# A change to a kernel

A Trainium2 kernel in raw Bass. Each change is traced through the code before it is run; then its result is given, and at the end why.

## The inputs

From the reference program:

~~~python
kernel_name = 'mk_gnn_resnorm_d4_gnn_r8_44db38'
~~~

The reference program's inputs, by name, type and shape:

~~~text
x: float32 [6250, 128]
src: int32 [100000]
dst: int32 [100000]
edge_attr_128: float32 [100000, 128]
edge_type_3: int32 [100000]
edge_weight: float32 [100000]
L0_gnn_u: float32 [64, 128]
L0_gnn_W0: float32 [128, 384]
L0_gnn_b0: float32 [128]
L0_gnn_W1: float32 [128, 128]
L0_gnn_b1: float32 [128]
L0_gnn_W2: float32 [128, 128]
L0_gnn_b2: float32 [128]
L0_gnn_g0: float32 [128]
L0_gnn_bt0: float32 [128]
L0_gnn_g1: float32 [128]
L0_gnn_bt1: float32 [128]
L0_gnn_g2: float32 [128]
L0_gnn_bt2: float32 [128]
L1_gnn_W: float32 [128, 128]
L1_gnn_b: float32 [128]
L2_gnn_Wmsg: float32 [3, 256, 128]
L2_gnn_bmsg: float32 [3, 128]
L2_gnn_Wupd: float32 [256, 128]
L2_gnn_bupd: float32 [128]
L2_gnn_gamma: float32 [128]
L2_gnn_beta: float32 [128]
L3_gnn_W: float32 [128, 128]
L3_gnn_b: float32 [128]
L3_gnn_gamma: float32 [128]
L3_gnn_beta: float32 [128]
~~~

## The kernel

This version passes the check below. Parts that the changes do not touch are left out, as marked.

~~~python
from contextlib import ExitStack
import concourse.bass as bass
from concourse import mybir
ALU = mybir.AluOpType
ACT = mybir.ActivationFunctionType
AX_X = mybir.AxisListType.X
F32 = mybir.dt.float32
BF16 = mybir.dt.bfloat16
I32 = mybir.dt.int32
U32 = mybir.dt.uint32
DVE = mybir.EngineType.DVE
PE = mybir.EngineType.PE
SP = mybir.EngineType.SP
P = 128
N = 6250
E = 100000
D = 128
TYPES = 3
# ... lines 19 to 24 left out
CB = 7
ARING = 4
# ... lines 27 to 33 left out
HB = 14
# ... lines 35 to 38 left out
BLK = 4
BLK_SHIFT = 2
MAXB = (E + (BLK - 1) * GROUPS * GROUPS) // BLK
NBLK = MAXB + P
ZSPAN = 2048
TILES = 258
RING = 6
RR = TILES // RING
assert (MAXB + GROUPS * (P - 1)) // P <= TILES and RR * RING == TILES
assert NBLK - ZSPAN <= E // BLK
HALVES = 2 * RR
# ... lines 50 to 52 left out
MIXR = TILES // MIX
assert TILES == MIX * MIXR + RING
SPAN = {1: RING, 2: MIX, 3: RING}
TURNS = {1: RR, 2: MIXR + 1, 3: RR}
BEGUN = {1: 0, 2: RR, 3: RR + MIXR + 1}
# ... lines 58 to 62 left out
P_ONE, P_TYPE, P_W, P_DST, P_SRC, P_TO = 0, 1, 4, 5, 6, 7
ONE = D
ROW_A = D + PAY
ROW_G = D + 6
AW = D + 5
# ... lines 68 to 83 left out
class Chain:
    def __init__(self, eng, sem):
        self.eng, self.sem, self.n, self.at = eng, sem, 0, None
    def mark(self, ins):
        self.n += 1
        ins.then_inc(self.sem, 1)
        return self.n if self.at is None else self.at + (self.n - self.start)
    def last(self):
        return self.n if self.at is None else self.at + (self.n - self.start)
# ... lines 93 to 96 left out
    def enter(self, i, per):
        self.start, self.per, self.at = self.n, per, i * per + self.n
    def leave(self, turns):
        assert self.n - self.start == self.per, (self.n - self.start, self.per)
        self.n = self.start + self.per * turns
        self.at = None
def gnn_kernel(nc, x, src, dst, edge_attr, edge_type, edge_weight, u, W0, b0, W1, b1, W2, b2,
               g0, bt0, g1, bt1, g2, bt2, L1W, L1b, Wmsg, bmsg, Wupd, bupd, gam2, bet2,
               W3, b3, gam3, bet3, out):
    with ExitStack() as ctx:
        def sb(name, shape, dt=F32):
            return ctx.enter_context(nc.sbuf_tensor(name, shape, dt))
# ... lines 109 to 120 left out
        big = sb("big", [P, 2 * GROUPS * D + GROUPS * AW])
        pays_raw = sb("pays_raw", [P, TILES * BLK * PAY])
        ring_raw = sb("ring_raw", [P, ARING * CB * ROW_A])
        hot_raw = sb("hot_raw", [P, RING * BLK * P])
# ... lines 125 to 129 left out
        sums = sums_flat.rearrange("p (g w) -> p g w", w=AW)
# ... lines 131 to 142 left out
        def work(at, n):
            assert at + n <= GROUPS * AW
            return sums_flat[:, at:at + n], at + n
        hot1_f, at = work(0, 2 * GROUPS * HB)
        hot1 = hot1_f.bitcast(BF16).rearrange("p (s k g c) -> p s k g c", s=2, k=2, g=GROUPS)
        hot2_f, at = work(0, 2 * GROUPS * CB)
        hot2 = hot2_f.bitcast(BF16).rearrange("p (s k g c) -> p s k g c", s=2, k=2, g=GROUPS)
        src_hot_f, at = work(2 * GROUPS * HB, CB * P)
        src_hot = src_hot_f[0:GROUPS].bitcast(F16).rearrange("p (s n) -> p s n", s=2)
        next_f, at = work(at, GROUPS)
        next_rows = next_f[0:GROUPS]
        bases_f, at = work(at, 2 * 2 * GROUPS)
        bases = bases_f[0:GROUPS].bitcast(F16).rearrange("p (s k w) -> p s k w", s=2, k=2)
        counts_f, at = work(at, CB * GROUPS)
        counts = counts_f[0:GROUPS].bitcast(F16).rearrange("p (s n) -> p s n", s=2)
        prod_f, at = work(at, CB * 2 * GROUPS)
        prod = prod_f.rearrange("p (j k g) -> p j k g", j=CB, k=2)
        junk_f, at = work(at, CB * P // 2)
        junk = junk_f.bitcast(BF16).rearrange("p (j n) -> p j n", j=CB)
        src_bc_f, at = work(at, ARING * CB * P // 2)
# ... lines 163 to 168 left out
        slot_rows = ring_raw[:, 0:RING * BLK * ROW_A].rearrange("p (s w) -> p s w", s=RING)
        node_rows = ring_raw[:, 0:RING * BLK * ROW_G].rearrange("p (s w) -> p s w", s=RING)
# ... lines 171 to 174 left out
        hots = hot_raw[:, :].rearrange("p (s n) -> p s n", s=RING)
        hots3 = hot_raw[:, :].rearrange("p (s t n) -> p s t n", s=2, t=TYPES)
        own_shares = zr[:, 2:6, :].rearrange("p (t k) d -> p t k d", k=2)
        zeros = hot_raw[:, 0:BLK * BLK * ROW_A]
        lane_ids = sb("lane_ids", [P, P])
        ident = sb("ident", [P, P])
        ident_h = sb("ident_h", [P, P], BF16)
        before = sb("before", [P, P])
# ... lines 183 to 202 left out
        first_b = sb("first_b", [GROUPS, 2, GROUPS])
        heads = sb("heads", [GROUPS, 12])
        heads_i = sb("heads_i", [GROUPS, 2], I32)
        last_b = sb("last_b", [GROUPS, GROUPS + 1], U32)
        zero_idx = sb("zero_idx", [LASTP, LASTB], U32)
        key_bc = pays_raw[:, COLS * PAY:COLS * PAY + ARING * CB * P // 2].bitcast(I16).rearrange(
            "p (s n) -> p s n", s=ARING)
        rank = sb("rank", [P, 2, CB])
        found = sb("found", [P, 2, CB, 2])
        idx_edges = sb("idx_edges", [P, ARING, CB], U32)
        blk_i = sb("blk_i", [P, CB], I32)
        tile_on = B[0:GROUPS, 0:2 * TILES].rearrange("p (k t) -> p k t", k=2)
        tile_f = B[0:1, COLS:COLS + 2 * TILES].rearrange("p (k t) -> p k t", k=2)
        back = sb("back", [P, 2, TILES])
        at_blk = sb("at_blk", [1, 2, TILES], I32)
        at_sum = sb("at_sum", [1, 2, TILES], I32)
        at_x = sb("at_x", [1, TILES], I32)
        at_msg = sb("at_msg", [1, TILES], I32)
        local0 = B[:, 2 * COLS:2 * COLS + TILES]
        away = B[:, 3 * COLS:3 * COLS + 2 * TILES].rearrange("p (k t) -> p k t", k=2)
        to_blk = sb("to_blk", [P, TILES], U32)
        idx_blk = sb("idx_blk", [P, RING], U32)
# ... lines 225 to 231 stand in the diff
        rstd = sb("rstd", [P, GROUPS])
        nmr = sb("nmr", [P, GROUPS])
        rcnt = sb("rcnt", [P, GROUPS])
        ctype = sb("ctype", [P, TYPES, GROUPS])
        dinv = sb("dinv", [P, GROUPS])
        deg = sb("deg", [P, 3, GROUPS])
        wraw = zt[:, 0:6, :]
        wT = sb("wT", [P, 6, D])
        wcat = sb("wcat", [P, 8, D])
        w3 = sb("w3", [P, D])
        cols = sb("cols", [P, 13])
        bc_src = A[0:1, 0:VECTORS * D]
        bc = sb("bc", [P, VECTORS, D])
        bias0 = sb("bias0", [P, 1])
        bn_st = sb("bn_st", [P, NBN, 6])
        bn_mv = sb("bn_mv", [P, 2])
        bn_c = sb("bn_c", [P, 4, 4])
        ps = ctx.enter_context(nc.psum_tensor("ps", [P, 8, 512], F32))
        lanes_turned = ps[0:LCOLS, 6:8, :].rearrange("p b n -> p (b n)").bitcast(BF16)[:, 0:LTURNS * P].rearrange(
            "p (q n) -> p q n", q=LTURNS)
        lane_turn = zr[0:LCOLS, :, :].rearrange("p j d -> p (j d)")[:, 0:LTURNS * P // 2].bitcast(BF16).rearrange(
            "p (q n) -> p q n", q=LTURNS)
        lane_bc = [v[:, :, :].rearrange("p j d -> p (j d)")[:, 0:LANE_SETS * BLK * P // 2].bitcast(BF16).rearrange(
            "p (r n) -> p r n", r=LANE_SETS) for v in (zr, zt)]
        def bank(b, n=512):
            return ps[:, b, 0:n]
# ... lines 258 to 278 left out
        lanes_chain, lanes_ready = sem("lanes_chain"), sem("lanes_ready")
        rows_in = [sem(f"rows_in{r}") for r in range(RING)]
        kept, hot_ready, products, added = sem("kept"), sem("hot_ready"), sem("products"), sem("added")
        cols_ready, shown, src_hots, gathered, staged = (sem(s) for s in (
            "cols_ready", "shown", "src_hots", "gathered", "staged"))
# ... lines 284 to 307 left out
        def tslot(j, base=0):
            return ps[:, base + j // 4, (j % 4) * D:(j % 4 + 1) * D]
        def tslots(base=0):
            return banks(base, STEP * D)
# ... lines 312 to 339 left out
        def _(sp):
# ... lines 341 to 360 left out
            def load_keys(r, a):
                for to, v, n in ((key_bc, key_rows, P), (src_bc, src_rows, P // 2)):
                    sp.dma_start(to[0:n, a, :], v[bass.ds(r * CB, CB), :].rearrange("c n -> (c n)")[None, :].broadcast_to(
# ... lines 364 to 410 left out
            def load_tiles(q):
                table, rows, k = (slots, slot_rows, 0) if q == 0 else (gbuf, node_rows, 1)
                with sp.Fori(0, RR) as i:
                    at = loaded(at_blk, k, i, SP, MAXB)
                    for r in range(RING):
                        sp.wait_ge(products, i * RING + (q * TILES + r + 1))
                        if q < 2:
                            sp.wait_ge(kept, i * RING + (q * TILES + r + 1))
                        sp.dma_start(rows[:, r, :], table[bass.ds(at[r], P), :]).then_inc(rows_in[r], 16)
# ... lines 420 to 422 left out
            for layer in range(1, 4):
                if layer == 2:
# ... lines 425 to 431 left out
                    with sp.Fori(0, MIXR + 1) as i:
                        for r in range(RING):
                            sp.wait_ge(src_hots, i * RING + (TILES - RING + r + 1))
                            sp.sem_inc(issued, 1)
                            sp.dma_start(lane_bc[r // LANE_SETS][:, r % LANE_SETS, :],
                                         lane_rows[bass.ds(i * (MIX * BLK) + r * BLK, BLK), :].rearrange(
                                             "c n -> (c n)")[None, :].broadcast_to([P, BLK * P])).then_inc(rows_in[r], 16)
                    sp.wait_ge(fetched_sent, 16 * MIXR)
                for r in range(RING):
                    sp.wait_ge(sent[r], 16 * (BEGUN[layer] + TURNS[layer]))
                load_tiles(layer)
# ... lines 443 to 454 left out
        def _(pool):
# ... lines 456 to 459 left out
            for k, by in ((0, 64), (1, 1)):
                steps.mark(pool.iota(group_f[:, k, :, :], [[by, GROUPS], [0, HB]], base=0, channel_multiplier=0,
                                     allow_small_or_imprecise_dtypes=True))
            pool.iota(lane_ids[:, :], [[1, P]], base=1, channel_multiplier=0,
                      allow_small_or_imprecise_dtypes=True).then_inc(consts, 1)
            pool.iota(row64[:, :], [[0, 1]], base=0, channel_multiplier=64,
                      allow_small_or_imprecise_dtypes=True).then_inc(consts, 1)
            pool.iota(row128[:, :], [[0, 1]], base=0, channel_multiplier=-P,
                      allow_small_or_imprecise_dtypes=True).then_inc(consts, 1)
            pool.iota(row_t[:, :], [[P, TYPES]], base=1 - P, channel_multiplier=1,
                      allow_small_or_imprecise_dtypes=True).then_inc(consts, 1)
            pool.iota(tile_ids[:, :], [[1, TILES]], base=0, channel_multiplier=0,
# ... lines 472 to 476 left out
            pool.affine_select(out=before[:, :], in_=ones[:, :], pattern=[[1, P]], base=0,
                               channel_multiplier=-1, compare_op=ALU.is_gt, fill=0.0).then_inc(consts, 1)
            pool.affine_select(out=ident[:, :], in_=ones[:, :], pattern=[[-1, P]], base=0,
                               channel_multiplier=1, compare_op=ALU.is_equal, fill=0.0).then_inc(consts, 1)
# ... lines 481 to 485 left out
            for t in range(TYPES):
                pool.tensor_scalar(pay8[:, :, P_TYPE + t], type_i, float(t), None, ALU.is_equal).then_inc(pays_ready, 1)
            pool.tensor_copy(pay8[:, :, P_W], w_f).then_inc(pays_ready, 1)
            pool.tensor_scalar(pay8[:, :, P_DST], dst_i, 1.0, None, ALU.add).then_inc(pays_ready, 1)
            pool.tensor_scalar(pay8[:, :, P_SRC], src_i, 1.0, None, ALU.add).then_inc(pays_ready, 1)
# ... lines 491 to 497 left out
                    bounds_check=NBLK - 1, oob_is_err=False).then_inc(last_zero, 16)
            pool.wait_ge(last_zero, 16 * LASTB)
            pool.sem_inc(issued, 1)
            edges = slots.rearrange("b (k w) -> (b k) w", k=BLK)
            def scatter_edges(i, u, arrived, lanes=(P,) * CB):
                pool.wait_ge(staged_a, i * ARING + (u + 1))
                pool.sem_inc(issued, 1)
                pool.wait_ge(placed, i * ARING + (u + 1))
                pool.sem_inc(issued, 1)
                pool.wait_ge(edge_in[u], arrived)
                pool.sem_inc(issued, 1)
                for j, n in enumerate(lanes):
                    pool.indirect_dma_start(
                        edges, bass.IndirectOffsetOnAxis(idx_edges[0:n, u, j:j + 1], 0),
                        edge_rows[0:n, u, j, :], None).then_inc(scattered[u], 16)
            with pool.Fori(0, ROUNDS - 1) as i:
                for u in range(ARING):
                    scatter_edges(i, u, i * 16 + 16)
            for u in range(ARING - 1):
                scatter_edges(ROUNDS - 1, u, 16 * ROUNDS)
            scatter_edges(ROUNDS - 1, ARING - 1, 16 * ROUNDS + 16, (P,) * LEFT + (TAIL,))
            steps = Chain(pool, lanes_chain)
            key_s = pays_raw[:, :].rearrange("p (t k w) -> p t k w", k=BLK, w=PAY)
# ... lines 521 to 530 stand in the diff
            steps.link(pool.tensor_tensor(away[:, 0, :], away[:, 0, :], key_s[:, :, 0, P_TO], ALU.add))
            pool.tensor_copy(to_blk[:, :], away[:, 0, :]).then_inc(lanes_ready, 1)
            for t, by in ((0, -P), (2, P)):
                part = big[:, 2 * GROUPS * D - TILES * BLK:2 * GROUPS * D].rearrange("p (t k) -> p t k", k=BLK)
                steps.link(pool.tensor_scalar(part, key_s[:, :, :, P_TYPE + t], float(by), None, ALU.mult))
                steps.link(pool.tensor_tensor(lane_f, lane_f, part, ALU.add))
            steps.mark(pool.tensor_copy(fetch_list[:, :, BLK], away[:, 0, RING:MIX * MIXR:MIX]))
            far = key_s[:, RING:MIX * MIXR:MIX]
            steps.mark(pool.tensor_scalar(fetch_g, far[:, :, :, P_TYPE + 2], 2.0, None, ALU.mult))
            steps.link(pool.tensor_scalar(fetch_f, far[:, :, :, P_SRC], float(TYPES), -float(TYPES), ALU.mult, ALU.add))
            steps.link(pool.tensor_tensor(fetch_f, fetch_f, far[:, :, :, P_TYPE + 1], ALU.add))
            steps.link(pool.tensor_tensor(fetch_f, fetch_f, fetch_g, ALU.add))
# ... lines 543 to 549 stand in the diff
                    pool.sem_inc(issued, 1)
                    pool.indirect_dma_start(
                        gbuf, bass.IndirectOffsetOnAxis(idx_blk[:, r:r + 1], 0), node_rows[:, r, :], None,
                        bounds_check=NBLK - 1, oob_is_err=False).then_inc(sent[r], 16)
                def fetch_messages(i, k):
                    if k == 0:
                        pool.wait_ge(fetch_listed, i + 1)
                        pool.sem_inc(issued, 1)
                    pool.indirect_dma_start(
                        fetched_rows[:, k, 0:D], None, msg_rows,
                        bass.IndirectOffsetOnAxis(fetch_idx[:, k:k + 1], 0)).then_inc(fetched, 16)
                def scatter_fetched(i):
                    pool.wait_ge(fetched, i * (16 * BLK) + 16 * BLK)
                    pool.sem_inc(issued, 1)
                    pool.indirect_dma_start(
                        gbuf, bass.IndirectOffsetOnAxis(fetch_idx[:, BLK:BLK + 1], 0),
                        fetched_rows[:, :, :].rearrange("p k w -> p (k w)"), None,
                        bounds_check=NBLK - 1, oob_is_err=False).then_inc(fetched_sent, 16)
                if layer == 2:
                    pool.wait_ge(msgs_out, 16 * STEPS)
                    pool.sem_inc(issued, 1)
                    with pool.Fori(0, MIXR) as i:
                        for r in range(RING):
# ... lines 573 to 578 left out
                else:
                    with pool.Fori(0, RR) as i:
# ... lines 581 to 584 left out
            pool.wait_ge(gathered, RING * (1 + BEGUN[3]))
            pool.memset(sums_flat, 0.0).then_inc(sums_zero2, 1)
            def add_own(i, first, count=2):
# ... lines 588 to 591 left out
                pool.tensor_tensor(b, b, bc[:, 2 + TYPES:3 + TYPES, :].broadcast_to([P, count, D]), ALU.add)
# ... lines 593 to 598 left out
            for i in range(STEPS):
                t = Bt[:, i * STEP:(i + 1) * STEP, :]
                pool.wait_ge(b_normed, (i + 1) * STEP)
                pool.tensor_tensor(t, t, bc[:, 0:1, :].broadcast_to([P, STEP, D]), ALU.mult).then_inc(scaled_b, 1)
                pool.wait_ge(scaled_b, i + 1)
                pool.tensor_tensor(t, t, bc[:, 1:2, :].broadcast_to([P, STEP, D]), ALU.add).then_inc(
# ... lines 605 to 610 left out
        def _(act):
            act.sem_inc(staged, 3)
            act.sem_inc(kept, RING)
            def place_batch(i, u):
# ... lines 615 to 619 left out
                act.copy(counts[:, u % 2, :], counts_of(u % 2)).then_inc(counts_taken, 1)
                if not first_of(i):
                    act.wait_ge(scattered[u], i * (16 * CB))
                act.copy(edge_rows[:, u, :, D:D + P_TO], pay8[:, bass.ds(r * CB, CB), 0:P_TO]).then_inc(staged_a, 1)
            def turn_nodes(i, js):
                for j in js:
                    g = i * STEP + j
                    act.copy(zr[:, j, :], X[:, bass.ds(g, 1), :].rearrange("p a d -> p (a d)")).then_inc(
                        prep_in, 1)
                    act.wait_ge(xt_done, g + 1)
                    act.copy(A[:, bass.ds(g * D, D)], bank(7, D)).then_inc(xt_copied, 1)
            act.wait_ge(keys_t, 2)
            act.copy(src_t, turned_keys(0)).then_inc(src_t_out, 1)
# ... lines 633 to 637 left out
            for k in range(6):
                act.wait_ge(prep_t, k + 1)
                act.copy(wT[:, k, :], bank(7, D)).then_inc(prep_out, 1)
            for k in range(2):
                act.wait_ge(prep_t, 6 + k + 1)
                n = min(4, VECTORS - 4 * k)
                act.copy(bc[:, 4 * k:4 * k + n, :].rearrange("p k d -> p (k d)"), bank(7, n * D)).then_inc(
                    prep_out, 1)
            act.wait_ge(prep_t, 9)
            act.activation(bias0[:, :], ps[:, 7, 0:1], ACT.Identity, bias=cols[:, 1:2]).then_inc(prep_out, 1)
            act.wait_ge(x_in, 32)
            with act.Fori(2, 2 + STEPS) as i:
                for u in range(ARING):
                    place_batch(i, u)
                    turn_nodes(i - 2, range(2 * u, min(2 * u + 2, STEP)))
            with act.Fori(2 + STEPS, ROUNDS) as i:
                for u in range(ARING):
                    place_batch(i, u)
            def keep(q):
                with act.Fori(0, RR) as i:
                    for r in range(RING):
                        act.wait_ge(rows_in[r], i * 16 + (16 * RR * q + 16))
                        if q == 0:
                            act.copy(pays[:, bass.ds(i * RING + r, 1), :].rearrange("p a (k w) -> p (a k) w", k=BLK),
# ... lines 662 to 669 stand in the diff
                    for r in range(RING):
                        act.wait_ge(gathered, i * RING + (RING + base + r + 1))
                        if layer > 1 or not first_of(i):
# ... lines 673 to 679 stand in the diff
                                ins = act.activation(rows[:, j, 0:D], parts[:, j, :], ACT.Copy,
                                                     scale=pays_raw[:, bass.ds(at * (BLK * PAY) + (j * PAY + P_W), 1)])
                        else:
                            ins = act.copy(rows[:, :, 0:D], parts)
                        if layer == 1:
                            ins = act.copy(rows[:, :, D:ROW_G], pays[:, bass.ds(at, 1), :].rearrange(
                                "p a (k w) -> p (a k) w", k=BLK)[:, :, 0:ROW_G - D])
                        ins.then_inc(staged, 1)
                        if layer == 2 and r == 0 and mixed:
                            if not first_of(i):
                                act.wait_ge(fetched_sent, i * 16)
                            act.copy(fetch_idx[:, :], fetch_list[:, bass.ds(i, 1), :].rearrange(
                                "p a k -> p (a k)")).then_inc(fetch_listed, 1)
                if layer == 1:
                    act.wait_ge(turned_lanes, 1)
                    act.copy(lane_turn, lanes_turned).then_inc(lane_rows_made, 1)
                send_tiles(0)
                if layer == 2:
                    with act.Fori(1, 1 + STEPS) as i:
                        send_tiles(i)
                        normalise(X, i - 1, st["g2"]["z"], STEP, x_normed)
                with act.Fori(1 + STEPS if layer == 2 else 1, TURNS[layer] - (layer == 2)) as i:
                    send_tiles(i)
                if layer == 2:
                    send_tiles(MIXR, False)
            keep(0)
            def copy_t(stage, i):
                act.wait_ge(st[stage]["t"], i + 1)
                act.copy(zt_flat, tslots()).then_inc(st[stage]["c"], 1)
            def relu_cols(stage, i, bias):
                for h in range(2):
                    act.wait_ge(st[stage]["m"], i * 2 + (h + 1))
                    act.activation(A[:, bass.ds(i * (2 * HALF) + h * HALF, HALF)], bank(2 + h, HALF),
                                   ACT.Relu, bias=bias).then_inc(st[stage]["r"], 1)
            def bn_sqrt(k):
                act.wait_ge(bnsd_in, k + 1)
                act.activation(bn_c[:, k, 0:1], bn_mv[:, 1:2], ACT.Sqrt, bias=eps_col[:, :]).then_inc(
# ... lines 717 to 727 left out
            def affine_all(stage, k):
                def affine_cols(i):
                    for j in range(STEP):
                        act.activation(zr[:, j, :], A[:, bass.ds((i * STEP + j) * D, D)], ACT.Identity,
                                       bias=bn_c[:, k, 3:4], scale=bn_c[:, k, 2:3]).then_inc(st[stage]["z"], 1)
# ... lines 733 to 738 left out
            def ln_sqrt(k, i=None):
                part = slice(None) if i is None else bass.ds(i * STEP, STEP)
                act.wait_ge(mv_done, sum(MV_COUNT[:k - 1]) + 1 if i is None else i + (sum(MV_COUNT[:k - 1]) + 1))
                act.activation(sd[:, part], mv[:, 1, part], ACT.Sqrt,
                               bias=eps_col[:, :]).then_inc(sd_done, 1)
            def normalise(v, i, ready, count, done):
                act.wait_ge(ready, i * count + count)
                for j in range(STEP):
                    g = i * STEP + j
                    t = v[:, bass.ds(g, 1), :].rearrange("p a d -> p (a d)")
                    act.activation(t, t, ACT.Identity, bias=nmr[:, bass.ds(g, 1)],
# ... lines 750 to 755 left out
            def g2_copy(i):
# ... lines 757 to 759 left out
                act.copy(zt2[:, :, :].rearrange("p j d -> p (j d)"), tslots(4)).then_inc(st["g2"]["c"], 1)
            def g2_operands(i):
                act.wait_ge(f1_scaled, i + 1)
                for j in range(STEP):
                    g = i * STEP + j
                    act.activation(zr2[:, j, :], X[:, bass.ds(g, 1), :].rearrange("p a d -> p (a d)"),
                                   ACT.Identity, bias=nmr[:, bass.ds(g, 1)],
# ... lines 767 to 788 left out
            def own_in(i, first, count=2):
                if not first_of(i):
                    act.wait_ge(st["h2"]["t"], i)
                for k in range(count):
                    ins = act.copy(zr[:, k, :], X[:, bass.ds(first + k, 1), :].rearrange("p a d -> p (a d)"))
                ins.then_inc(st["h2"]["z"], 1)
            def own_t(i, count=2):
# ... lines 796 to 798 left out
                act.copy(zt_flat[:, 0:count * D], bank(4, count * D)).then_inc(st["h2"]["c"], 1)
            def own_scaled(i, first, count=2):
# ... lines 801 to 803 left out
                for k in range(count):
                    for t in range(TYPES):
                        to = At[:, bass.ds(first + k, 1), :].rearrange("p a d -> p (a d)") if t == 0 else own_shares[:, t - 1, k, :]
                        act.activation(to, ps[:, 5 + k, t * D:(t + 1) * D], ACT.Copy,
                                       scale=ctype[:, t, bass.ds(first + k, 1)])
                act.copy(Bt[:, bass.ds(first, count), :],
# ... lines 810 to 841 left out
            with act.Fori(0, STEPS) as i:
                for j in range(Z_CUT, STEP):
                    g = i * STEP + j
                    ins = act.activation(At[:, bass.ds(g, 1), :].rearrange("p a d -> p (a d)"),
                                         X[:, bass.ds(g, 1), :].rearrange("p a d -> p (a d)"), ACT.Identity,
                                         bias=small[:, 1, bass.ds(g, 1)], scale=small[:, 0, bass.ds(g, 1)])
# ... lines 848 to 865 left out
            with act.Fori(0, STEPS) as i:
                for j in range(Y_CUT, STEP):
                    g = i * STEP + j
                    t = X[:, bass.ds(g, 1), :].rearrange("p a d -> p (a d)")
                    act.activation(t, t, ACT.Identity, bias=nmr[:, bass.ds(g, 1)],
                                   scale=rstd[:, bass.ds(g, 1)]).then_inc(y_ready2, 1)
        @block.tensor
        def _(pe):
            pe.sem_inc(products, RING)
            pe.sem_inc(gathered, RING)
# ... lines 876 to 905 left out
            def count_batch(i, u):
                r, s = i * ARING + u, u % 2
                for j in range(CB):
                    ins = pe.matmul(counts_of(s)[:, j * GROUPS:].rearrange("p (n g) -> p n g", g=GROUPS),
                                    hot2[:, s, 0, :, j],
                                    hot2[:, s, 1, :, j][:, None, :].broadcast_to([P, CB - j, GROUPS]),
                                    start=j == 0, stop=j == CB - 1, skip_group_check=True)
                ins.then_inc(counted, 1)
            def look_up(u, j):
                s = u % 2
                to, hot = looked_up(s)[:, j, 0:2 * GROUPS], src_hot[:, s, j * P:(j + 1) * P]
                pe.matmul(to, hot, bases[:, s, 0, :], start=True, stop=False, skip_group_check=True)
                ins = pe.matmul(to, hot, bases[:, s, 1, :], start=False, stop=j == 0, skip_group_check=True)
                if j:
                    ins = pe.matmul(to[:, 0:GROUPS], hot, counts[:, s, (j - 1) * GROUPS:j * GROUPS], start=False,
# ... lines 921 to 942 left out
            for k in range(6):
                if k:
                    pe.wait_ge(prep_out, k)
                pe.transpose(bank(7, D), wraw[:, k, :], ident[:, :]).then_inc(prep_t, 1)
            pe.wait_ge(prep_out, 6)
            for k in range(2):
# ... lines 949 to 951 left out
                pe.matmul(bank(7, n), ones[0:1, :], bc_src[0:1, 4 * k * D:4 * k * D + n],
# ... lines 953 to 956 left out
            with pe.Fori(2, 2 + STEPS) as i:
                for u in range(ARING):
                    look_up_batch(i, u)
                    for j in range(2 * u, min(2 * u + 2, STEP)):
                        pe.wait_ge(prep_in, (i - 2) * STEP + (j + 1))
                        pe.transpose(bank(7, D), zr[:, j, :], ident[:, :]).then_inc(xt_done, 1)
# ... lines 963 to 970 left out
            for k, b in ((0, 5), (1, 1)):
                pe.matmul(bank(b, TILES), row128[0:GROUPS, 0:1].broadcast_to([GROUPS, P]), tile_on[:, k, :],
                          start=True, stop=True)
                pe.matmul(bank(b + 1, TILES), heads[:, 8 + k:9 + k].broadcast_to([GROUPS, P]), tile_on[:, k, :],
                          start=True, stop=True)
                pe.matmul(bank(b + 2, TILES), ones[0:GROUPS, :], tile_on[:, k, :],
                          start=True, stop=True).then_inc(tile_done, 1)
            def reduce(q):
                width = ONE + 1 if q == 0 else AW if q == 1 else D
                def one_round(i, beside=False):
                    for r in range(RING):
                        t = i * RING + r
                        rows = (slot_rows if q == 0 else node_rows)[:, r, :].rearrange("p (k w) -> p k w", k=BLK)
                        pe.wait_ge(hot_ready, t + (q * TILES + 1))
                        pe.wait_ge(added, t + (q * TILES + 1))
                        pe.wait_ge(rows_in[r], i * 16 + (16 * (RR * q + (MIXR + 1) * (q // 2)) + 16))
                        for j in range(BLK):
                            ins = pe.matmul(bank(r % 3, width), hots[:, r, j * P:(j + 1) * P], rows[:, j, 0:width],
                                            start=j == 0, stop=j == BLK - 1)
                        ins.then_inc(products, 1)
                        if beside and r == 0:
                            own_turn(i + 1)
                        if beside and r == RING // 2:
                            own_wide(i + 1)
                if q == 2:
                    with pe.Fori(0, OWN_SETS) as i:
                        one_round(i, True)
                with pe.Fori(OWN_SETS if q == 2 else 0, RR) as i:
                    one_round(i)
            def gather(layer):
                base = BEGUN[layer] * RING
                nodes = X[:, :, :].rearrange("p g d -> p (g d)") if layer == 1 else A
                def show_lanes(i, r):
                    h, k = r // (RING // 2), r % (RING // 2)
                    pe.wait_ge(cols_ready, i * 2 + ((layer // 2) * HALVES + h + 1))
                    for j in range(BLK):
                        ins = pe.matmul(bank(r % 3)[:, j * P:(j + 1) * P],
                                        lane_cols[:, h, k * BLK + j:k * BLK + j + 1].broadcast_to([P, P]),
                                        ident_h[:, :], start=True, stop=True)
                    ins.then_inc(shown, 1)
                def gather_tiles(i, ahead=RING):
                    at = loaded(at_msg if layer == 2 else at_x, None, i, PE, (GROUPS - 1) * D * (TYPES if layer == 2 else 1),
# ... lines 1013 to 1021 stand in the diff
                                                    msgs_flat[:, bass.ds(at[r] + t * D, D)],
                                                    start=t == 0, stop=t == TYPES - 1)
                            else:
                                ins = pe.matmul(to, hots[:, r, j * P:(j + 1) * P], nodes[:, bass.ds(at[r], D)],
                                                start=True, stop=True)
                        ins.then_inc(gathered, 1)
                        if layer != 2 and r < ahead:
                            show_lanes(i + (r + 3) // RING, (r + 3) % RING)
                if layer == 1:
                    pe.wait_ge(lanes_ready, 4)
                    for q in range(LTURNS):
                        ins = pe.transpose(lanes_turned[:, q, :], lanes_t[:, q * LCOLS:(q + 1) * LCOLS], ident_h[:, :])
                    ins.then_inc(turned_lanes, 1)
                if layer != 2:
                    for r in range(3):
                        show_lanes(0, r)
                with pe.Fori(0, TURNS[layer] - 1) as i:
                    gather_tiles(i)
                gather_tiles(TURNS[layer] - 1, RING - 3)
            def own_turn(i, count=2):
                pe.wait_ge(st["h2"]["z"], i + 1)
                if not first_of(i):
                    pe.wait_ge(st["h2"]["c"], i)
                for k in range(count):
                    ins = pe.transpose(bank(4, count * D)[:, k * D:(k + 1) * D], zr[:, k, :], ident[:, :])
                ins.then_inc(st["h2"]["t"], 1)
            def own_wide(i, count=2):
# ... lines 1049 to 1051 left out
                for k in range(count):
                    ins = pe.matmul(bank(5 + k), zt[:, k, :],
# ... lines 1054 to 1056 left out
            def turn(stage, i, operands=zr, base=0):
                for j in range(STEP):
                    pe.wait_ge(st[stage]["z"], i * STEP + (j + 1))
                    ins = pe.transpose(tslot(j, base), operands[:, j, :], ident[:, :])
                ins.then_inc(st[stage]["t"], 1)
            reduce(0)
            def mlp0(i):
                for h in range(2):
                    pe.matmul(bank(2 + h, HALF), wT[:, 0, :],
                              A[:, bass.ds(i * (2 * HALF) + h * HALF, HALF)], start=True, stop=False)
                    pe.matmul(bank(2 + h, HALF), wT[:, 1, :],
# ... lines 1068 to 1076 left out
            for k, stage in ((1, "mlp1"), (2, "mlp2")):
                def sublayer(i):
                    for h in range(2):
                        pe.matmul(bank(2 + h, HALF), wT[:, 2 + k, :],
# ... lines 1081 to 1103 left out
            def g2_wide(i):
                pe.wait_ge(st["g2"]["c"], i + 1)
                for j in range(STEP):
                    pe.wait_ge(st["g2"]["r"], i * STEP + (j + (2 if j == 0 else 1)))
                    pe.matmul(bank(6 + j % 2, TYPES * D), zt2[:, j, :],
# ... lines 1109 to 1153 left out
            def f3(i):
                for h in range(2):
                    pe.matmul(bank(2 + h, HALF), w3[:, :], zt_flat[:, h * HALF:(h + 1) * HALF],
# ... lines 1157 to 1169 left out
        def _(dve):
# ... lines 1171 to 1188 left out
            def hot_pairs(b, s):
                dve.tensor_tensor(hot1[:, s], sg[:, :, None, bass.ds(b * HB, HB)].broadcast_to([P, 2, GROUPS, HB]),
                                  group_e[:, :, :, :], ALU.is_equal).then_inc(hot1_ready, 1)
# ... lines 1192 to 1202 left out
            def ceil_shift(to, to_i, of, up, shift):
                link(dve.tensor_scalar(to, of, float(up), None, ALU.add))
                link(dve.tensor_copy(to_i, to))
                link(dve.tensor_scalar(to_i, to_i, shift, None, ALU.arith_shift_right))
                return dve.tensor_copy(to, to_i)
# ... lines 1208 to 1228 left out
            link(dve.tensor_scalar(blocks_f[:, 2, :], blocks_f[:, 0, :], 0.0, NOWHERE, ALU.is_equal, ALU.mult))
# ... lines 1230 to 1241 left out
            def show(i, u):
                r, s = i * ARING + u, u % 2
                dve.tensor_tensor(hot2[:, s], sg[:, :, None, bass.ds(r * CB, CB)].broadcast_to([P, 2, GROUPS, CB]),
                                  group_e[:, :, :, 0:CB], ALU.is_equal).then_inc(hot2_ready, 1)
                dve.wait_ge(key_in[u], i * 32 + 32)
                dve.tensor_scalar(src_hot[:, s, :], src_bc[0:GROUPS, u, :], row64[0:GROUPS, :], None, ALU.is_equal).then_inc(
# ... lines 1248 to 1250 left out
                for j in range(CB):
                    ins = dve.scalar_tensor_tensor(out=junk[:, j, :], in0=key_bc[:, u, j * P:(j + 1) * P], scalar=key_f[:, bass.ds(r * CB + j, 1)],
                                                   in1=before[:, :], op0=ALU.is_equal, op1=ALU.mult,
# ... lines 1254 to 1256 left out
            def next_bases(i, u):
                r, s = i * ARING + u, u % 2
                to = bases[:, 1 - s, :, 0:GROUPS]
# ... lines 1260 to 1265 left out
                dve.tensor_copy(to[:, 0, :], next_rows).then_inc(bases_steps, 1)
                dve.wait_ge(bases_steps, r * 2 + 2)
                dve.tensor_tensor(to[:, 1, :], next_rows, to[:, 0, :], ALU.subtract).then_inc(bases_ready, 1)
            def place(i, u):
                r, s = i * ARING + u, u % 2
                dve.wait_ge(looked, r + 1)
                dve.tensor_tensor(prod[:, :, :, :],
                                  looked_up(s)[:, :, 0:2 * GROUPS].rearrange("p j (k g) -> p j k g", k=2),
                                  hot2[:, s, 1].rearrange("p g j -> p j g")[:, :, None, :].broadcast_to(
# ... lines 1275 to 1289 left out
            def place_round(i, ahead=ARING):
                for u in range(ARING):
                    if u < ahead:
# ... lines 1293 to 1303 left out
                mark(dve.tensor_scalar(tile_on[:, k, :], tile_ids[:, :], heads[:, 6 + k:7 + k], None, ALU.is_ge))
            link(dve.tensor_scalar(tile_f[:, 0, :], tile_ids[0:1, :], float(P), -float(MAXB), ALU.mult, ALU.add))
            for k in range(2):
                link(dve.scalar_tensor_tensor(out=tile_on[:, k, :], in0=tile_ids[:, :], scalar=heads[:, 10 + k:11 + k],
                                              in1=tile_on[:, k, :], op0=ALU.is_lt, op1=ALU.mult))
            dve.sem_inc(tile_ready, 1)
            dve.wait_ge(looked, BATCHES)
            link(dve.memset(sums_flat, 0.0))
            for k, b in ((0, 5), (1, 1)):
                dve.wait_ge(tile_done, k + 1)
                mark(dve.tensor_copy(back[:, k, :], bank(b, TILES)))
                link(dve.tensor_tensor(tile_f[:, 1, :], tile_f[:, 0, :], ps[0:1, b + 2, 0:TILES], ALU.mult))
                link(dve.scalar_tensor_tensor(out=at_blk[:, k, :], in0=tile_f[:, 1, :], scalar=float(MAXB),
                                              in1=ps[0:1, b + 1, 0:TILES], op0=ALU.add, op1=ALU.add))
                mark(dve.tensor_scalar(at_sum[:, k, :], back[0:1, k, :], -AW / P, None, ALU.mult))
                if k == 0:
                    mark(dve.tensor_scalar(at_x[:, :], back[0:1, 0, :], -1.0, None, ALU.mult))
                    mark(dve.tensor_scalar(at_msg[:, :], back[0:1, 0, :], -float(TYPES), None, ALU.mult))
            wait(chain.last())
            dve.sem_inc(at_ready, 1)
            def reduce(q, sums_from=None):
                width = ONE + 1 if q == 0 else AW if q == 1 else D
                k = 0 if q == 0 else 1
# ... lines 1327 to 1358 stand in the diff
                half = RING // 2 * BLK
                def take_cols(i, h):
                    dve.tensor_copy(lane_cols[:, h, :], lanes[:, bass.ds(i * (2 * half) + h * half, half)]).then_inc(
                        cols_ready, 1)
                def one_hots(i, ahead=True):
                    for r in range(RING):
                        if layer == 2:
                            dve.wait_ge(rows_in[r], i * 16 + (16 * RR * 2 + 16))
                            dve.wait_ge(gathered, i * RING + (base + RING - 2 + r + 1))
                            for t in range(TYPES):
                                ins = dve.tensor_scalar(hots3[:, r % 2, t, :],
                                                        lane_bc[r // LANE_SETS][:, r % LANE_SETS, :], row_t[:, t:t + 1], None,
                                                        ALU.is_equal)
                        else:
                            dve.wait_ge(shown, i * RING + (layer // 2 * TILES + r + 1))
                            dve.wait_ge(gathered, i * RING + (base + r + 1))
                            ins = dve.tensor_scalar(hots[:, r, :], bank(r % 3), row_t[:, 1:2], None, ALU.is_equal)
                        ins.then_inc(src_hots, 1)
                        if layer != 2 and ahead and r % (RING // 2) == RING // 2 - 1:
                            take_cols(i + 1, r // (RING // 2))
                if layer != 2:
                    take_cols(0, 0)
                    take_cols(0, 1)
                with dve.Fori(0, TURNS[layer] - 1) as i:
                    one_hots(i)
                one_hots(TURNS[layer] - 1, False)
# ... lines 1385 to 1417 left out
            def normalised(to, v, g):
                return dve.tensor_scalar(to, tile(v, g), rstd[:, bass.ds(g, 1)], nmr[:, bass.ds(g, 1)],
# ... lines 1420 to 1470 left out
            dve.wait_ge(lanes_ready, 4)
# ... lines 1472 to 1474 left out
            link(dve.tensor_scalar(deg[:, 0, :], sums[:, :, AW - 1], 1.0, None, ALU.add))
# ... lines 1476 to 1488 left out
            def f1_results(i, messages=None, operands=None):
                dve.wait_ge(st["f1"]["m"], i + 1)
                link(dve.tensor_tensor(grouped(tslots(2)), grouped(tslots(2)),
                                       bc[:, 3 + TYPES:4 + TYPES, :].broadcast_to([P, STEP, D]), ALU.add))
# ... lines 1493 to 1503 left out
            def g2_results(i, js=range(STEP)):
                for j in js:
                    dve.wait_ge(st["g2"]["m"], i * STEP + (j + 1))
                    dve.tensor_tensor(tile(msgs, i * STEP + j), bank(6 + j % 2, TYPES * D),
# ... lines 1508 to 1535 left out
            dve.wait_ge(gathered, RING * (1 + BEGUN[3]))
# ... lines 1537 to 1560 left out
                chain.enter(i, 7)
                f2_results(i, i + 2)
                chain.leave(STEPS - 2)
            f2_results(STEPS - 2)
            f2_results(STEPS - 1)
            ln_count[0] += 1
            def add_gelu(i):
                dve.wait_ge(gelu_done, i + 1)
                link(dve.scalar_tensor_tensor(out=step_of(X, i), in0=step_of(X, i), scalar=2.0,
                                              in1=step_of(Bt, i), op0=ALU.mult, op1=ALU.add))
                group_stats(X, i)
            with dve.Fori(0, STEPS) as i:
                chain.enter(i, 1)
                add_gelu(i)
                chain.leave(STEPS)
            layer_norm_scale()
            mark(dve.tensor_tensor(small[:, 0, :], rstd[:, :], dinv[:, :], ALU.mult))
            link(dve.tensor_tensor(small[:, 1, :], nmr[:, :], dinv[:, :], ALU.mult))
            dve.sem_inc(z_scaled, 1)
            with dve.Fori(0, STEPS) as i:
                for j in range(Z_CUT):
                    g = i * STEP + j
                    ins = dve.tensor_scalar(tile(At, g), tile(X, g), small[:, 0, bass.ds(g, 1)],
                                            small[:, 1, bass.ds(g, 1)], ALU.mult, ALU.add)
                ins.then_inc(st["g3"]["r"], 1)
            source_hots(3)
            reduce(3, (sums_zero2, 2))
            def f3_operands(i):
                for j in range(STEP):
                    g = i * STEP + j
                    dve.scalar_tensor_tensor(out=zr[:, j, :], in0=tile(sums, g)[:, 0:D],
                                             scalar=dinv[:, bass.ds(g, 1)], in1=tile(At, g),
                                             op0=ALU.mult, op1=ALU.add).then_inc(st["f3"]["z"], 1)
            dve.wait_ge(loops_ready, GROUPS)
            blocks = 0
            for i in range(STEPS):
                if i:
                    dve.wait_ge(st["f3"]["t"], i)
                f3_operands(i)
                if i > 1:
                    dve.wait_ge(st["f3"]["r"], 2 * (i - 1))
                    while (blocks + 1) * BN_COLS <= (i - 1) * STEP * P:
                        column_stats(blocks)
                        blocks += 1
            batch_norm(3, "f3", blocks)[1].then_inc(bn_in, 1)
            dve.wait_ge(x_normed, 2 * GROUPS)
            add_to_nodes("x3")
            dve.sem_inc(y_scaled, 1)
            with dve.Fori(0, STEPS) as i:
                for j in range(Y_CUT):
                    g = i * STEP + j
                    normalised(tile(X, g), X, g).then_inc(y_ready, 1)
# ... lines 1613 to 1632 left out
~~~

## The check

Each version is built for the chip and then run in the instruction-level simulator with its race detector on. The run must end, and the outputs must be finite and agree with the reference within bounds. A version can fail by a data race, a semaphore race, a deadlock, NaN or inf, wrong values, a read of memory that it has not written, or a refusal by the build. The simulator fills memory that was never written with NaN and refuses most reads of bytes that still belong to an earlier tile. The race detector takes semaphore waits and drains, with what follows from them, as order. Queue order serves between TensorE's matmuls and transposes, except in the row-tile case below; on another engine it does not order a compute instruction's write after an earlier compute instruction's read, whatever the distance. It also counts as data races, when nothing orders them, two engines on one PSUM bank and 32-partition quadrant, reads included; two matmuls from different row tiles of one tiling mode into one bank and quadrant; and two Pool instructions in which different Q7 cores both read or both write the same 16 partitions, the cores being counted from each operand's start partition. A wait on an engine's compute instruction covers its earlier compute instructions. Most reads of SBUF or PSUM bytes last written under another tensor's name are refused, padding included.

## Change 1, to the kernel above

~~~diff
--- before.py
+++ after.py
@@ -225,7 +225,7 @@
         lanes = sb("lanes", [P, TILES * BLK], BF16)
         lanes_t = sb("lanes_t", [P, TILES * BLK], BF16)
         lane_cols = sb("lane_cols", [P, 2, RING // 2 * BLK], BF16)
-        dst_key = sb("dst_key", [P, TILES * BLK])
+        dst_lane = sb("dst_lane", [P, TILES * BLK])
         stats = sb("stats", [P, GROUPS, 6])
         mv = sb("mv", [P, 2, GROUPS])
         sd = sb("sd", [P, GROUPS])
@@ -521,10 +521,10 @@
             pool.wait_ge(kept, RING + TILES)
             pool.wait_ge(at_ready, 1)
             steps.mark(pool.tensor_tensor(local0[:, :], key_s[:, :, 0, P_SRC], back[:, 0, :], ALU.add))
-            lane_f = dst_key[:, :].rearrange("p (t k) -> p t k", k=BLK)
+            lane_f = dst_lane[:, :].rearrange("p (t k) -> p t k", k=BLK)
             steps.link(pool.tensor_tensor(lane_f, key_s[:, :, :, P_SRC],
                                           back[:, 0, :, None].broadcast_to([P, TILES, BLK]), ALU.add))
-            pool.tensor_copy(lanes[:, :], dst_key[:, :]).then_inc(lanes_ready, 1)
+            pool.tensor_copy(lanes[:, :], dst_lane[:, :]).then_inc(lanes_ready, 1)
             steps.mark(pool.tensor_scalar(away[:, 0, :], local0[:, :], 0.5, NOWHERE, ALU.is_lt, ALU.mult))
             steps.link(pool.tensor_scalar(away[:, 1, :], local0[:, :], P + 0.5, NOWHERE, ALU.is_gt, ALU.mult))
             steps.link(pool.tensor_tensor(away[:, 0, :], away[:, 0, :], away[:, 1, :], ALU.add))
@@ -543,7 +543,7 @@
             steps.link(pool.tensor_scalar(fetch_f, fetch_f, 0.0, None, ALU.max))
             pool.tensor_copy(fetch_list[:, :, 0:BLK], fetch_f).then_inc(lanes_ready, 1)
             pool.wait_ge(lanes_ready, 3)
-            pool.tensor_copy(lanes_t[:, :], dst_key[:, :]).then_inc(lanes_ready, 1)
+            pool.tensor_copy(lanes_t[:, :], dst_lane[:, :]).then_inc(lanes_ready, 1)
             def scatter_blocks(layer):
                 def scatter_block(i, r):
                     pool.wait_ge(staged, i * RING + (BEGUN[layer] * RING + 3 + r + 1))
@@ -662,8 +662,9 @@
                                      slot_rows[:, r, :].rearrange("p (k w) -> p k w", k=BLK)[:, :, D:ROW_A]).then_inc(
                                 kept, 1)
                         else:
-                            act.copy(dst_key[:, bass.ds(i * (RING * BLK) + r * BLK, BLK)],
-                                     node_rows[:, r, :].rearrange("p (k w) -> p k w", k=BLK)[:, :, AW]).then_inc(kept, 1)
+                            act.activation(dst_lane[:, bass.ds(i * (RING * BLK) + r * BLK, BLK)],
+                                           node_rows[:, r, :].rearrange("p (k w) -> p k w", k=BLK)[:, :, AW],
+                                           ACT.Identity, bias=back[:, 1, bass.ds(i * RING + r, 1)]).then_inc(kept, 1)
             def send(layer):
                 base = BEGUN[layer] * RING
                 def send_tiles(i, mixed=True):
@@ -673,7 +674,7 @@
                             act.wait_ge(sent[r], i * 16 + 16 * BEGUN[layer])
                         act.copy(idx_blk[:, r:r + 1], to_blk[:, bass.ds(i * SPAN[layer] + r, 1)])
                         rows = node_rows[:, r, :].rearrange("p (k w) -> p k w", k=BLK)
-                        parts = bank(3 + r % 3).rearrange("p (k d) -> p k d", k=BLK)
+                        parts = bank(r if layer == 2 else 3 + r % 3).rearrange("p (k d) -> p k d", k=BLK)
                         at = i * SPAN[layer] + r
                         if layer == 3:
                             for j in range(BLK):
@@ -1013,9 +1014,9 @@
                                 SPAN[layer])
                     for r in range(RING):
                         pe.wait_ge(src_hots, i * RING + (base + r + 1))
-                        pe.wait_ge(staged, i * RING + (base + r + 1))
+                        pe.wait_ge(staged, i * RING + (base + r + 1 - (3 if layer == 2 else 0)))
                         for j in range(BLK):
-                            to = bank(3 + r % 3)[:, j * P:(j + 1) * P]
+                            to = bank(r if layer == 2 else 3 + r % 3)[:, j * P:(j + 1) * P]
                             if layer == 2:
                                 for t in range(TYPES):
                                     ins = pe.matmul(to, hots3[:, r % 2, t, j * P:(j + 1) * P],
@@ -1327,32 +1328,41 @@
                 def one_hot(i, r):
                     dve.wait_ge(products, i * RING + (q * TILES + r + 1))
                     at = i * RING + r
-                    if q < 2:
-                        dve.wait_ge(rows_in[r], i * 16 + (16 * RR * q + 16))
-                        rows = (slot_rows if q == 0 else node_rows)[:, r, :].rearrange("p (k w) -> p k w", k=BLK)
-                        key = rows[:, :, (D + P_SRC if q == 0 else AW):][:, :, 0:1]
-                    else:
-                        key = dst_key[:, bass.ds(at * BLK, BLK)][:, :, None]
+                    dve.wait_ge(rows_in[r], i * 16 + (16 * RR * q + 16))
+                    rows = (slot_rows if q == 0 else node_rows)[:, r, :].rearrange("p (k w) -> p k w", k=BLK)
+                    key = rows[:, :, (D + P_SRC if q == 0 else AW):][:, :, 0:1]
                     dve.scalar_tensor_tensor(out=hots[:, r, :].rearrange("p (k d) -> p k d", k=BLK),
                                              in0=key.broadcast_to([P, BLK, P]), scalar=back[:, k, bass.ds(at, 1)],
                                              in1=lane_ids[:, None, :].broadcast_to([P, BLK, P]),
                                              op0=ALU.add, op1=ALU.is_equal).then_inc(hot_ready, 1)
-                def tiles(i, ahead=RING):
+                def two_hots(i, h):
+                    dve.wait_ge(products, i * RING + (q * TILES + 2 * h + 2))
+                    lane = dst_lane[:, bass.ds(i * (RING * BLK) + 2 * h * BLK, 2 * BLK)][:, :, None]
+                    dve.tensor_tensor(hot_raw[:, 2 * h * BLK * P:(2 * h + 2) * BLK * P].rearrange("p (k d) -> p k d", d=P),
+                                      lane.broadcast_to([P, 2 * BLK, P]),
+                                      lane_ids[:, None, :].broadcast_to([P, 2 * BLK, P]), ALU.is_equal).then_inc(hot_ready, 2)
+                def tiles(i, more=True):
                     at = loaded(at_sum, k, i, DVE, (GROUPS - 1) * AW)
                     for r in range(RING):
                         dve.wait_ge(products, i * RING + (q * TILES + RING + r + 1))
                         dve.wait_ge(added, i * RING + (q * TILES + r + 3))
                         to = sums_flat[:, bass.ds(at[r], width)]
                         dve.tensor_tensor(to, to, bank(r % 3, width), ALU.add).then_inc(added, 1)
-                        if r < ahead:
+                        if q < 2 and (more or r < RING - 3):
                             one_hot(i + (r + 3) // RING, (r + 3) % RING)
-                for r in range(3):
-                    one_hot(0, r)
+                        if q > 1 and r % 2 and (more or r < 2):
+                            two_hots(i + (r + 3) // RING, (r + 3) % RING // 2)
+                if q < 2:
+                    for r in range(3):
+                        one_hot(0, r)
+                else:
+                    for h in range(2):
+                        two_hots(0, h)
                 if sums_from is not None:
                     dve.wait_ge(*sums_from)
                 with dve.Fori(0, RR - 1) as i:
                     tiles(i)
-                tiles(RR - 1, RING - 3)
+                tiles(RR - 1, False)
                 dve.wait_ge(added, 3 + (q + 1) * TILES)
             def source_hots(layer):
                 base = BEGUN[layer] * RING
~~~

### Trace

1. Hunks in order.
 - `dst_key` becomes `dst_lane`, same shape [P, 1032], fp32.
 - Pool's three uses take the new name.
 - `keep` for q=1: ACT now writes node row column AW plus `back[:, 1, tile]`, by an Identity activation.
 - `send_tiles`: layer 2 reads `bank(r)`, banks 0 to 5, instead of 3 to 5.
 - `gather_tiles`: layer 2 writes `bank(r)`, and its `staged` wait is lowered by 3.
 - DVE `reduce`: for q of 2 or 3, `two_hots` fills two slots of `hot_raw` per instruction and adds 2 to `hot_ready`. The prologue fills slots 0 to 3, where it filled 0 to 2. `tiles` has a new look-ahead.

2. Name. Every printed use of the old name is renamed, and the bytes have the same size. Pool writes `lane_f` before its reads; later ACT's `keep` writes all 43*6 tiles of 4 columns. An unseen use cannot be judged from here.

3. Does ACT read `back[:, 1, :]` after DVE wrote it? For q=1 ACT waits `rows_in[r]`. That DMA follows SP's `sp.wait_ge(products, i * RING + (q * TILES + r + 1))`, which is 259 at r=0. `products` starts at 6, so 253 tiles of q=0 must have run. Each needed `hot_ready`, and DVE gives that after the `back` copies. Ordered. The bias is a [P, 1] fp32 operand, and the values are small integers, so the sum equals the old `op0=ALU.add`. Both q=2 and q=3 used k=1, so storing the sum once is the same arithmetic.

4. Layer 2 banks. `staged` starts at 3. Tile t of the layer now waits for base + t - 2, so base + t - 5 tiles have been copied, which includes tile t-6, the previous user of bank r. Both sides name the same bank.
 At the entry from layer 1, the last gather tile on bank 3 was tile base-3. Layer 2's t=3 needs base-2 copied, which covers it; t=4 and t=5 go the same way.
 At the entry to layer 3, its first tile needs all but two of layer 2's tiles copied, so r=3 on bank 3 is drained.

5. Are banks 0 to 2 free during layer 2? `show_lanes` is skipped there. Layer 2's gather also waits `src_hots`, a DVE increment that follows DVE's earlier f1 work on banks 2 and 3. Afterwards `reduce(2)` on PE writes banks 0 to 2 only after `rows_in[r]`. Those loads follow `sp.wait_ge(sent[r], 16 * (BEGUN[layer] + TURNS[layer]))`, and the sends follow ACT's `staged`. So ACT's reads are finished. The lines between the f1 stage and the gather are partly left out.

6. `two_hots` counts. Each trip emits h=2 at r=1, (i+1, 0) at r=3 and (i+1, 1) at r=5. The last trip has `more` False and emits only r=1. In all 43*3*2 = 258. For q=2 `hot_ready` goes 516, 518, 520, and PE's t=0 wants 517, t=1 518. The slots are right.
 Added by 2 on a compute instruction: the Trainium skill's quick reference says compute semaphores increment by 1, so this is a small doubt about the build. Whether the builder refuses 2 is not shown.

7. Reuse of a slot inside one reduction. `two_hots(i, h)` waits for i*6 + q*258 + 2h + 2. With the initial 6, that value is reached when tile 6(i-1) + 2h+1 of this q is done, the last reader of the pair. For i=1, h=0, q=2 it is 524, and tile 1 gives 6+516+2 = 524. This closes for later trips and cannot deadlock: at r=3 the awaited tile is r=1, and DVE has already added that one.

8. The prologue, i=0: who last read slots 0 to 3 of `hot_raw`? `products` does not tell, because the gathers also read `hots` and `hots3`, and they count on `gathered`. For q=2 the printed line 1535 `dve.wait_ge(gathered, RING * (1 + BEGUN[3]))` asks for all of layer 2's gathers, provided it stands before `reduce(2)`, whose call is left out.

9. For q=3 the printed sequence is `source_hots(3)` then `reduce(3, (sums_zero2, 2))`. In the last turn, i=42, `one_hots` writes slots 0 to 5 for tiles 252 to 257. At r=5 its wait is `gathered` base+258; with the initial 6 that means tile 251 is done. So `gathered` orders none of the last turn's reads.
 Its other wait is `shown`, 258+252+6 = 516. PE emits that last show as `show_lanes(i + (r + 3) // RING, (r + 3) % RING)` from r=2 of the last turn, with `ahead` = RING - 3, right after gather tile 254. Seeing 516 therefore covers PE's gathers 252, 253 and 254, the readers of slots 0, 1 and 2. It does not cover tile 255, the reader of slot 3.

10. The old prologue wrote exactly slots 0, 1, 2. Slot 3 came at r=0 of `tiles`, after a wait for the first product of q=3, which PE issues after all gathers. The new prologue runs `two_hots(0, 1)`, writing `hot_raw[:, 2*512:4*512]`, slots 2 and 3, with the wait 774+4 = 778. After q=2 `products` already stands at 6+774 = 780, so this wait passes at once.
 PE's gather 255 reads `hots[:, 3, ...]` and also waits for ACT's `staged`, so it may well be pending when DVE arrives.

11. Does anything else order it? The `sums_from` wait comes after the prologue. `rows_in` is not read in the prologue for q=3, nor was it earlier. The end of `source_hots` borders left-out lines, so a wait there cannot be excluded, but none is printed. The explicit `gathered` wait beside the layer 2 call suggests the function carries none.

12. Weighing. Banks, counts, values and intra-reduction reuse close. What stays open is DVE's write of slot 3 at the start of `reduce(3)` against PE's read of slot 3 by gather tile 255, with no semaphore between them. It would be met as a data race, ahead of the wrong sums it could cause. The increment by 2 is a lesser risk. Forecast: a data race in SBUF.

Verdict before the run: it fails with a data race (chance of passing: 9 in 100).

### Result

The version failed with a data race.

~~~text
RaceCondition: Single-core race (core 0)
WRITE(hot_raw) without proper synchronization with prior op READ(hot_raw) which is PE instruction #13934, but this WRITE is only synchronized with PE instructions through #13933.
Prior Instruction I-6220 :  PE Matmult out=[dt.float32@ps_set+1536:[[4096, 128], [1, 128]]] in=[dt.float32@big_set:R[PE_tmp_6218][[19061, 128], [1, 128]], dt.float32@hot_raw_set+1536:[[3072, 128], [1, 128]]] start_tensor_calc=True stop_tensor_calc=True tile_size=(128, 128) tile_position=(0, 0) 
Current Instruction I-9942 : DVE TensorTensor out=[dt.float32@hot_raw_set+1024:[[3072, 128], [1, 1024]]] in=[dt.float32@dst_lane_set+8:[[1032, 128], [1, 8], [0, 128]], dt.float32@lane_ids_set:[[128, 128], [0, 8], [1, 128]]] op=AluOpType.is_equal  update:S[hot_ready]+=2
~~~

## Trying a fix

Steps 9 to 11 found this: PE #13934 reads `hot_raw` from 1536, slot 3, while DVE's `two_hots(0, 1)` writes 1024 to 2047. DVE is ordered only through #13933. The prologue needs a `gathered` wait covering every gather of its layer; waiting there keeps the paired writes.

~~~diff
--- before.py
+++ after.py
@@ -1357,4 +1357,5 @@
                         one_hot(0, r)
                 else:
+                    dve.wait_ge(gathered, RING * (1 + BEGUN[q] + TURNS[q]))
                     for h in range(2):
                         two_hots(0, h)
~~~

`gathered` starts at 6 and gains 6 a turn, so RING * (1 + BEGUN[q] + TURNS[q]) is reached exactly at the layer's last gather. For q=2 it equals the printed wait. Layer 3's gathers need DVE's hot columns, already issued, and ACT's `staged`, so a deadlock looks unlikely. The race came late, leaving little hidden behind it: reduction 3 repeats the slot pattern that reduction 2 got through. Left-out lines keep some risk. Chance of passing: 90 in 100.

The patched version passed the check.

The run bears out the forecast; the repaired version has not been run on a chip. The patch cures the fault and keeps the paired writes. It asks for somewhat more than the race needs: `two_hots(0, 0)` now waits too, and gathers 256 and 257 read slots 4 and 5, so their overlap with the prologue is given up. For q=2 the wait repeats the printed one. No other printed place shows the slip.

## Why change 1 failed

A write by one engine into a buffer that another still reads needs a wait that covers that very read; the failing message reports a write whose waits stop one PE instruction short of the read, and the Trainium skill's architecture overview says that engines run in parallel and synchronize only through semaphores. Before the change, the `shown` wait protected the prologue's slots and the first product of q=3 protected slot 3. A chip could be harmed too: DVE could overwrite one-hots that PE still reads.

The trace in hindsight. Steps 9 and 10 decided it, and both recount correctly. Step 8 only misnumbers the `gathered` wait it quotes, which stands at line 1536, not 1535.

Step 11 could not exclude a wait in left-out lines; the failing run shows that none covered tile 255. The doubt of step 6, an increment of 2, is settled for the builder and simulator: the message prints `update:S[hot_ready]+=2`, and the patched version keeps it. Steps 4 and 7, on the banks and on reuse inside a reduction, raised nothing further in the passing run. Steps 5 and 8 leaned partly on unprinted ordering. The passing run raised nothing on step 5. It does not test step 8, because the patch puts the `gathered` wait into reduction 2 itself; there the failing run counts, which got past that prologue without it.

To carry over. When a prologue is widened to fill one more slot of a shared buffer, find the last reader of that extra slot in the preceding phase and check that some wait reaches it, since a counter of another phase's work may already be satisfied.
